# A change to a kernel

A Trainium2 kernel in Tile for eight cores. Each change is traced through the code before it is run; then its result is given, and at the end why.

## The inputs

From the reference program:

~~~python
kernel_name = 'mk_flamingo_gated_d1_seqx_r4_c9df8a'
~~~

The reference program's inputs, by name, type and shape, before any split over the cores:

~~~text
x: bfloat16 [16, 128, 1024]
ctx_4096: bfloat16 [16, 128, 1024]
g_xattn: bfloat16 [1]
g_ffn: bfloat16 [1]
L0_xattn_Wq: bfloat16 [1024, 1024]
L0_xattn_bq: bfloat16 [1024]
L0_xattn_Wk: bfloat16 [1024, 1024]
L0_xattn_bk: bfloat16 [1024]
L0_xattn_Wv: bfloat16 [1024, 1024]
L0_xattn_bv: bfloat16 [1024]
L0_xattn_interference: bfloat16 [16, 4, 4]
L0_xattn_amp: bfloat16 [1]
L0_xattn_Wo: bfloat16 [1024, 1024]
L0_xattn_bo: bfloat16 [1024]
L0_ffn_W_org: bfloat16 [1024, 1024]
L0_ffn_lora_down: bfloat16 [8, 1024, 64]
L0_ffn_lora_up: bfloat16 [8, 64, 1024]
L0_ffn_lora_keys: bfloat16 [8, 128]
L0_ffn_Wq: bfloat16 [128, 1024]
~~~

## The kernel

This version passes the check below.

~~~python
import ml_dtypes
import numpy as np
from concourse import bass, mybir
from concourse.libnrt import (
    PhysicalAddress,
    get_dma_mask_from_physical,
    logical_to_physical_core_id,
)
F32 = mybir.dt.float32
BF = mybir.dt.bfloat16
I32 = mybir.dt.int32
ALU = mybir.AluOpType
ACT = mybir.ActivationFunctionType
AX = mybir.AxisListType
GROUPS = [list(range(8))]
def input_shard_spec():
    a = ("core_a", "core_b", "hbm")
    return {"x": (a, None, None), "ctx_4096": (a, None, None)}
def _consts():
    p = np.arange(128)
    h2, d, i = p // 64, (p // 4) % 16, p % 4
    mask = np.zeros((128, 2, 4, 16))
    for r in range(128):
        mask[r, h2[r], :, d[r]] = 1.0
    delta = np.zeros((128, 4))
    delta[p, i] = 1.0
    rows = np.stack([0.25 * ((p // 16) % 2 == 0), 0.25 * ((p // 16) % 2 == 1)], 1)
    mean = np.full((128, 1), 1.0 / 128)
    wide = np.concatenate([np.eye(128), mask.reshape(128, 128), delta, rows, mean], 1)
    sel = np.stack([(h2 == r // 4) & (i == r % 4) for r in range(8)]).astype(float)
    half = np.zeros((8, 256))
    half[0, 0:64] = 1.0
    half[0, 128 + 64:256] = 1.0
    return wide.astype(ml_dtypes.bfloat16), np.concatenate([sel, half], 1).astype(ml_dtypes.bfloat16)
def kernel(tc, ins, outs):
    nc = tc.nc
    V, S, G, T = nc.vector, nc.scalar, nc.gpsimd, nc.tensor
    out = outs[0]
    wide_np, narrow_np = _consts()
    wide_d = nc.inline_tensor(wide_np, name="cst_wide")
    narrow_d = nc.inline_tensor(narrow_np, name="cst_narrow")
    with (
        tc.sbuf_pool(name="w", bufs=1) as wp,
        tc.sbuf_pool(name="act", bufs=1) as ap,
        tc.sbuf_pool(name="rot", bufs=3) as rp,
        tc.psum_pool(name="ps2", bufs=2) as ps2,
        tc.psum_pool(name="ps1", bufs=4) as ps1,
        tc.manual_schedule(engines={mybir.EngineType.PE, mybir.EngineType.SP, mybir.EngineType.DVE,
                                    mybir.EngineType.Pool, mybir.EngineType.Activation}),
    ):
        x_sb = ap.tile([128, 2, 1024], BF, name="x_sb")
        ctxT = ap.tile([128, 8, 256], BF, name="ctxT")
        WT = {n: wp.tile([128, 8, 1024], BF, name=f"wT_{n}") for n in "kqvo"}
        src = {"k": ins["L0_xattn_Wk"], "q": ins["L0_xattn_Wq"], "v": ins["L0_xattn_Wv"],
               "o": ins["L0_xattn_Wo"], "f": ins["L0_ffn_W_org"]}
        down = wp.tile([128, 8, 8, 64], BF, name="down")
        up = wp.tile([128, 4, 1024], BF, name="up")
        wfqT = wp.tile([128, 8, 128], BF, name="wfqT")
        cst = wp.tile([128, 263], BF, name="cst")
        cst2 = wp.tile([8, 384], BF, name="cst2")
        small = wp.tile([32, 128], BF, name="small")
        i8 = wp.tile([8, 8, 4], BF, name="i8")
        gsc = wp.tile([128, 3], BF, name="gsc")
        bo_b = wp.tile([128, 1024], BF, name="bo_b")
        def wload(n, r0, r1):
            nc.sync.dma_start_transpose(out=WT[n][:, :, r0:r1], in_=src[n][r0:r1, :])
        with nc.allow_non_contiguous_dma(reason="small parameter loads"):
            def cload(b):
                nc.sync.dma_start_transpose(out=ctxT[:, :, b * 128:(b + 1) * 128], in_=ins["ctx_4096"][b])
            cload(0)
            wload("k", 0, 128)
            cload(1)
            wload("k", 128, 256)
            wload("k", 256, 384)
            wload("k", 384, 512)
            nc.sync.dma_start(out=x_sb[:, 0], in_=ins["x"][0])
            wload("k", 512, 640)
            nc.sync.dma_start(out=x_sb[:, 1], in_=ins["x"][1])
            wload("k", 640, 768)
            wload("k", 768, 1024)
            S.dma_start(out=cst[:], in_=wide_d[:, :])
            G.dma_start(
                out=i8[:],
                in_=ins["L0_xattn_interference"][:, :, :].rearrange("(c h) i j -> (h i) c j", h=2))
            G.dma_start(out=cst2[:], in_=narrow_d[:, :])
            for j, n in enumerate(("L0_xattn_bk", "L0_xattn_bq", "L0_xattn_bv")):
                (S if j else G).dma_start(out=small[8 * j:8 * j + 8, :], in_=ins[n][:].rearrange("(a b) -> a b", a=8))
            G.dma_start(out=small[24:32, :], in_=ins["L0_ffn_lora_keys"][:, :])
            for j, n in enumerate(("L0_xattn_amp", "g_xattn", "g_ffn")):
                G.dma_start(out=gsc[:, j:j + 1], in_=ins[n][:].unsqueeze(0).to_broadcast([128, 1]))
            for r in range(0, 1024, 256):
                wload("q", r, r + 256)
                wload("v", r, r + 256)
                if r == 0:
                    nc.sync.dma_start(out=bo_b[:], in_=ins["L0_xattn_bo"][:].unsqueeze(0).to_broadcast([128, 1024]))
            for r in range(0, 1024, 512):
                wload("o", r, r + 512)
            nc.sync.dma_start_transpose(out=wfqT[:], in_=ins["L0_ffn_Wq"][:, :])
            for c in range(8):
                nc.sync.dma_start(
                    out=down[:, c], in_=ins["L0_ffn_lora_down"][:, c * 128:(c + 1) * 128, :].rearrange("e p r -> p e r"))
        WT["f"] = wp.tile([128, 8, 1024], BF, name="wT_f", tag="wT_k")
        for r in range(0, 1024, 512):
            wload("f", r, r + 512)
        nc.sync.dma_start(
            out=up[:], in_=ins["L0_ffn_lora_up"][:, :, :].rearrange("e r o -> (e r) o").rearrange("(j p) o -> p j o", p=128))
        ident = cst[:, 0:128]
        mask4 = cst[:, 128:256]
        delta = cst[:, 256:260]
        rows = cst[:, 260:262]
        mean_col = cst[:, 262:263]
        sel = cst2[:, 0:128]
        half0 = cst2[0:1, 128:256]
        half1 = cst2[0:1, 256:384]
        warm = rp.tile([128, 512], BF, name="warm", tag="warm", bufs=1)
        V.memset(warm[:], 0.0)
        wps = ps2.tile([128, 512], F32, name="wps", tag="big")
        for _ in range(8):
            T.matmul(wps[:], lhsT=warm[:, 0:128], rhs=warm[:], start=True, stop=True)
        sc = ap.tile([128, 3], F32, name="sc")
        nhalf = ap.tile([128, 1], F32, name="nhalf")
        V.memset(nhalf[:], -0.5)
        ones = ap.tile([128, 1], BF, name="ones")
        V.memset(ones[:], 1.0)
        V.tensor_scalar(sc[:, 0:1], gsc[:, 0:1], 0.1, None, op0=ALU.mult)
        tgx, tgf = sc[:, 1:2], sc[:, 2:3]
        rowsf = ap.tile([128, 2], F32, name="rowsf")
        V.tensor_copy(rowsf[:], rows)
        S.activation(sc[:, 1:3], gsc[:, 1:3], ACT.Tanh)
        def stats(st, src_ap, h):
            V.bn_stats(st[:, h], src_ap[:, h * 512:(h + 1) * 512])
        def transpose8(src, evacs):
            for k in range(2):
                tp = ps1.tile([128, 4, 128], BF, name="tp", tag="mm")
                for c in range(4):
                    o = (4 * k + c) * 128
                    T.transpose(tp[:, c], src[:, o:o + 128], ident)
                evacs[k](tp[:], slice(4 * k, 4 * k + 4))
        xT = ap.tile([128, 8, 256], BF, name="xT")
        xns, sts, mvs, rss = {}, {}, {}, {}
        def ln_stats(b, src):
            sts[b] = rp.tile([128, 2, 6], F32, name="st", tag="st")
            for h in range(2):
                stats(sts[b], src, h)
        def ln_rstd(b):
            mvs[b] = rp.tile([128, 2], F32, name="mv", tag="mv")
            V.bn_aggr(mvs[b][:], sts[b][:])
            rss[b] = rp.tile([128, 1], F32, name="rstd", tag="rstd")
            V.tensor_scalar(rss[b][:], mvs[b][:, 1:2], 1e-5, None, op0=ALU.add)
            G.tensor_tensor(out=rss[b][:], in0=rss[b][:], in1=nhalf[:], op=ALU.pow)
        def ln_apply(b, src, dst, h):
            hs = slice(h * 512, (h + 1) * 512)
            V.tensor_scalar(dst[:, hs], src[:, hs], mvs[b][:, 0:1], rss[b][:], op0=ALU.subtract, op1=ALU.mult)
        xb = ap.tile([128, 2, 1024], F32, name="xb")
        bos = ap.tile([128, 1024], F32, name="bos", tag="O")
        def residual():
            G.tensor_scalar(bos[:], bo_b[:], tgx, None, op0=ALU.mult)
            for b in range(2):
                G.tensor_tensor(out=xb[:, b], in0=x_sb[:, b], in1=bos[:], op=ALU.add)
        KT = ap.tile([128, 8, 256], BF, name="KT")
        QP = ap.tile([128, 8, 2, 2, 128], BF, name="QP")
        VV = ap.tile([128, 2, 64, 17], BF, name="VV")
        E = ap.tile([128, 8, 2, 4, 2, 128], BF, name="E")
        G.memset(VV[:, :, :, 16:17], 1.0)
        raws = {}
        def bd_of(c):
            return BD[:, c].rearrange("p h j d -> p (h j d)")
        def proj(n, c, rhs, parts=1):
            ps = ps1.tile([128, 256], F32, name="pr", tag="mm")
            w = 256 // parts
            for k in range(parts):
                for i in range(8):
                    T.matmul(ps[:, k * w:(k + 1) * w], lhsT=WT[n][:, i, c * 128:(c + 1) * 128],
                             rhs=rhs[:, i, k * w:(k + 1) * w], start=(i == 0), stop=(i == 7))
            return ps
        def biased(n, j, c, ps):
            raw = rp.tile([128, 256], BF, name=f"raw_{n}", tag=f"raw_{n}")
            if n == "k":
                S.activation(raw[:], ps[:], ACT.Identity, bias=bias[:, 8 * j + c:8 * j + c + 1])
            else:
                V.tensor_scalar(raw[:], ps[:], bias[:, 8 * j + c:8 * j + c + 1], None, op0=ALU.add)
            raws[n, c] = raw
        def mix_k(c):
            pk = ps1.tile([128, 256], F32, name="pk", tag="mm")
            T.matmul(pk[:], lhsT=bd_of(c), rhs=raws["k", c][:], start=True, stop=True)
            S.copy(KT[:, c], pk[:])
        def mix_q(c):
            pq = ps1.tile([128, 256], F32, name="pq", tag="mm")
            T.matmul(pq[:], lhsT=bd_of(c), rhs=raws["q", c][:], start=True, stop=True)
            pqv = pq[:].rearrange("p (b t) -> p b t", b=2)
            V.tensor_tensor(out=QP[:, c], in0=pqv.unsqueeze(2).to_broadcast([128, 2, 2, 128]),
                            in1=rowsf[:].unsqueeze(1).unsqueeze(3).to_broadcast([128, 2, 2, 128]), op=ALU.mult)
        def mix_v(c):
            pv = ps1.tile([128, 2, 128], F32, name="pv", tag="mm")
            for b in range(2):
                T.matmul(pv[:, b], lhsT=raws["v", c][:, b * 128:(b + 1) * 128], rhs=bd_of(c), start=True, stop=True)
            S.copy(VV[:, :, 8 * c:8 * c + 8, 0:16], pv[:].rearrange("p b (h d) -> p b h d", h=8))
        def scores(c):
            sps = [ps2.tile([128, 2, 512], F32, name="sp", tag="big") for _ in range(2)]
            for g in range(4):
                for b in range(2):
                    T.matmul(
                        sps[g // 2][:, g % 2, b * 256:(b + 1) * 256],
                        lhsT=KT[32 * g:32 * g + 32, c, b * 128:(b + 1) * 128],
                        rhs=QP[32 * g:32 * g + 32, c, b].rearrange("p a t -> p (a t)"),
                        start=True, stop=True)
            for gp in range(2):
                S.activation(E[:, c, :, 2 * gp:2 * gp + 2].rearrange("p b g a t -> p g b (a t)"),
                             sps[gp][:].rearrange("p g (b f) -> p g b f", b=2), ACT.Exp)
        O = ap.tile([128, 2, 1024], BF, name="O")
        OT = ap.tile([128, 8, 2, 128], BF, name="OT")
        rcp = ap.tile([128, 2, 4, 16], F32, name="rcp")
        def attend(p, b):
            po = ps1.tile([128, 16, 17], F32, name="po", tag="mm")
            for hh in range(16):
                c, k = 2 * p + hh // 8, hh % 8
                T.matmul(po[:, hh], lhsT=E[:, c, b, k // 2, k % 2], rhs=VV[:, b, 16 * p + hh],
                         start=True, stop=True)
            V.reciprocal(rcp[:, b, p], po[:, :, 16])
            ov = O[:, b, p * 256:(p + 1) * 256].rearrange("p (h d j) -> p h j d", h=4, d=16)
            V.tensor_tensor(
                out=ov, in0=po[:, :, 0:16].rearrange("p (h j) d -> p h j d", h=4),
                in1=rcp[:, b, p].rearrange("p (h j) -> p h j", h=4).unsqueeze(3).to_broadcast([128, 4, 4, 16]),
                op=ALU.mult)
        def flip(p, b, evac=V.tensor_copy):
            tp = ps1.tile([128, 2, 128], BF, name="tpo", tag="mm")
            for k in range(2):
                o = p * 256 + k * 128
                T.transpose(tp[:, k], O[:, b, o:o + 128], ident)
            evac(OT[:, 2 * p:2 * p + 2, b], tp[:])
        ps0 = proj("k", 0, ctxT, parts=2)
        smT_ps = ps1.tile([128, 32], BF, name="smT_ps", tag="mm")
        T.transpose(smT_ps[:], small[:], ident[0:32, 0:32])
        bias = ap.tile([128, 24], F32, name="bias")
        V.tensor_copy(bias[:], smT_ps[:, 0:24])
        keysT = ap.tile([128, 8], BF, name="keysT")
        V.tensor_copy(keysT[:], smT_ps[:, 24:32])
        t_ps = ps1.tile([128, 8, 4], F32, name="t_ps", tag="mm")
        T.matmul(t_ps[:], lhsT=sel, rhs=i8[:], start=True, stop=True)
        tI = ap.tile([128, 8, 4], BF, name="tI")
        V.scalar_tensor_tensor(
            out=tI[:], in0=t_ps[:], scalar=sc[:, 0:1],
            in1=delta.unsqueeze(1).to_broadcast([128, 8, 4]), op0=ALU.mult, op1=ALU.add)
        BD = wp.tile([128, 8, 2, 4, 16], BF, name="BD")
        m4 = mask4.rearrange("p (h j d) -> p h j d", h=2, j=4)
        for h in range(2):
            V.tensor_tensor(
                out=BD[:, :, h], in0=m4[:, h].unsqueeze(1).to_broadcast([128, 8, 4, 16]),
                in1=tI[:].unsqueeze(3).to_broadcast([128, 8, 4, 16]), op=ALU.mult)
        for c in range(7):
            biased("k", 0, c, ps0 if c == 0 else proj("k", c, ctxT))
            if c >= 2:
                mix_k(c - 2)
            if c in (2, 3):
                b = c - 2
                ln_stats(b, x_sb[:, b])
                ln_rstd(b)
            if c in (3, 4):
                b = c - 3
                xns[b] = rp.tile([128, 1024], BF, name="xn", tag="xn", bufs=2)
                for h in range(2):
                    ln_apply(b, x_sb[:, b], xns[b], h)
            if c in (4, 5):
                b = c - 4
                transpose8(xns[b], [lambda tp, k, b=b: S.copy(xT[:, k, b * 128:(b + 1) * 128], tp)] * 2)
        residual()
        def values(c):
            biased("v", 2, c, proj("v", c, ctxT))
        for c in range(8):
            biased("q", 1, c, proj("q", c, xT))
            if c == 0:
                mix_k(5)
                mix_k(6)
                biased("k", 0, 7, proj("k", 7, ctxT))
            if c == 1:
                mix_k(7)
            if c >= 2:
                mix_v(c - 2)
            if c in (4, 6):
                for b in range(2):
                    attend((c - 4) // 2, b)
            if c in (5, 7):
                for b in range(2):
                    flip((c - 5) // 2, b)
            if c >= 1:
                scores(c - 1)
            if 1 <= c < 7:
                values(c - 1)
            mix_q(c)
        values(6)
        attend(2, 0)
        attend(2, 1)
        scores(7)
        x2 = xb
        y = ap.tile([128, 2, 1024], BF, name="y", tag="xT")
        yT = ap.tile([128, 8, 2, 128], BF, name="yT", tag="ctxT")
        HT = ap.tile([128, 2, 4, 128], BF, name="HT")
        pieces = [(0, 0, 512), (0, 512, 1024)] + [(1, o, o + 256) for o in range(0, 768, 256)]
        pieces += [(1, 768, 896), (1, 896, 1024)]
        obs = {(b, lo): ap.tile([128, hi - lo], BF, name=f"ob{b}_{lo}") for b, lo, hi in pieces}
        land = [wp.tile([128, 8, 1024], BF, name=f"land{n}", tag=f"wT_{n}") for n in "qv"]
        every = [land[b][:, 0:7, lo:hi] for b, lo, hi in pieces]
        pas = {}
        def project(b, h, lo, hi):
            for c in range(lo, hi):
                T.matmul(pas[b, h][:], lhsT=OT[:, c, b], rhs=WT["o"][:, c, h * 512:(h + 1) * 512],
                         start=(c == 0), stop=(c == 7))
        def residue(b, h):
            hs = slice(h * 512, (h + 1) * 512)
            V.scalar_tensor_tensor(out=x2[:, b, hs], in0=pas[b, h][:], scalar=tgx,
                                   in1=xb[:, b, hs], op0=ALU.mult, op1=ALU.add)
        def oproj(b, h, lo, hi):
            if lo == 0:
                pas[b, h] = (ps2 if b else ps1).tile([128, 512], F32, name="pa", tag="big" if b else "mm")
            project(b, h, lo, hi)
        def ln2(b):
            ln_stats(b, x2[:, b])
            ln_rstd(b)
            for h in range(2):
                ln_apply(b, x2[:, b], y[:, b], h)
        flag = rp.tile([1, 1], F32, name="flag", tag="flag", bufs=1)
        def check():
            flat = rcp[:].rearrange("p b g h -> p (b g h)")
            bad = rp.tile([128, 2, 128], BF, name="bad", tag="bad", bufs=1)
            G.tensor_scalar(bad[:, 0], flat, 1e30, None, op0=ALU.is_le)
            G.tensor_scalar(bad[:, 1], flat, 1e-30, None, op0=ALU.is_lt)
            return bad
        def raise_flag(bad):
            pg = ps1.tile([1, 256], F32, name="pg", tag="mm")
            T.matmul(pg[:], lhsT=ones[:], rhs=bad[:].rearrange("p x f -> p (x f)"), start=True, stop=True)
            line = rp.tile([1, 256], BF, name="line", tag="line", bufs=1)
            S.activation(line[:], pg[:], ACT.Copy, accum_out=flag[:])
        def attention_with_max():
            sub = wp.tile([128, 4, 2, 128], F32, name="sub", tag="wT_q")
            pr = wp.tile([128, 4, 2, 128], BF, name="probs", tag="wT_v")
            top = rp.tile([128, 4, 2], F32, name="top", tag="top", bufs=1)
            qs = rp.tile([128, 2, 128], BF, name="qs", tag="qs", bufs=1)
            ks = rp.tile([128, 128], BF, name="ks", tag="ks", bufs=1)
            KTi = KT[:].rearrange("p c (b t) -> p (c b) t", b=2)
            QPi = QP[:].rearrange("p c b a t -> p (c b) a t")
            Ei = E[:].rearrange("p c b g a t -> p (c b) g a t")
            with tc.For_i(0, 16, 1) as i:
                V.tensor_copy(qs[:], QPi[:, bass.ds(i, 1)].rearrange("p x a t -> p (x a) t"))
                V.tensor_copy(ks[:], KTi[:, bass.ds(i, 1)].rearrange("p x t -> p (x t)"))
                sqs = [ps1.tile([128, 2, 128], F32, name="sq", tag="mm") for _ in range(4)]
                for a in range(2):
                    for g in range(4):
                        rows = slice(32 * g, 32 * g + 32)
                        T.matmul(sqs[g][:, a], lhsT=qs[rows, a], rhs=ks[rows], start=True, stop=True)
                for g in range(4):
                    V.tensor_reduce(out=top[:, g], in_=sqs[g][:], axis=AX.X, op=ALU.max)
                    V.tensor_tensor(out=sub[:, g], in0=sqs[g][:], op=ALU.subtract,
                                    in1=top[:, g].unsqueeze(2).to_broadcast([128, 2, 128]))
                S.activation(pr[:].rearrange("p g a k -> p (g a k)"),
                             sub[:].rearrange("p g a k -> p (g a k)"), ACT.Exp)
                pt = ps1.tile([128, 4, 2, 128], BF, name="pt", tag="mm")
                for h in range(8):
                    T.transpose(pt[:, h // 2, h % 2], pr[:, h // 2, h % 2], ident)
                V.tensor_copy(Ei[:, bass.ds(i, 1)].rearrange("p x g a t -> p (x g) a t"), pt[:])
            Ep = E[:].rearrange("p (x c) b g a t -> p x c b g a t", c=2)
            Vp = VV[:].rearrange("p b (x h) d -> p x b h d", h=16)
            Op = O[:].rearrange("p b (x f) -> p x b f", x=4)
            OTp = OT[:].rearrange("p (x k) b t -> p x k b t", k=2)
            with tc.For_i(0, 4, 1) as i:
                x = bass.ds(i, 1)
                for b in range(2):
                    po = ps1.tile([128, 16, 17], F32, name="po", tag="mm")
                    for hh in range(16):
                        T.matmul(po[:, hh], lhsT=Ep[:, x, hh // 8, b, (hh % 8) // 2, hh % 2].rearrange("p x t -> p (x t)"),
                                 rhs=Vp[:, x, b, hh].rearrange("p x d -> p (x d)"), start=True, stop=True)
                    inv = rp.tile([128, 16], F32, name="inv", tag="inv", bufs=1)
                    V.reciprocal(inv[:], po[:, :, 16])
                    V.tensor_tensor(
                        out=Op[:, x, b].rearrange("p x (h d j) -> p (x h) j d", h=4, d=16),
                        in0=po[:, :, 0:16].rearrange("p (h j) d -> p h j d", h=4),
                        in1=inv[:].rearrange("p (h j) -> p h j", h=4).unsqueeze(3).to_broadcast([128, 4, 4, 16]),
                        op=ALU.mult)
                    tp = ps1.tile([128, 2, 128], BF, name="tpo", tag="mm")
                    for k in range(2):
                        T.transpose(tp[:, k], Op[:, x, b, k * 128:(k + 1) * 128].rearrange("p x f -> p (x f)"), ident)
                    V.tensor_copy(OTp[:, x, :, b].rearrange("p x k t -> p (x k) t"), tp[:])
            for b in range(2):
                V.scalar_tensor_tensor(out=xb[:, b], in0=bo_b[:], scalar=tgx, in1=x_sb[:, b],
                                       op0=ALU.mult, op1=ALU.add)
                for h in range(2 - b):
                    if b == 0:
                        pas[b, h] = ps1.tile([128, 512], F32, name="pa", tag="mm")
                    project(b, h, 0, 8)
            for h in range(2):
                residue(0, h)
            ln2(0)
        def ytrans(b):
            transpose8(y[:, b], [lambda tp, k: S.copy(yT[:, k, b], tp), lambda tp, k: V.tensor_copy(yT[:, k, b], tp)])
        mTs, qTs, cfs, phs = {}, {}, {}, {}
        def means(b):
            pm = ps1.tile([128, 8], F32, name="pm", tag="mm")
            for c in range(8):
                T.matmul(pm[:, c:c + 1], lhsT=y[:, b, c * 128:(c + 1) * 128], rhs=mean_col, start=True, stop=True)
            mTs[b] = rp.tile([128, 8], BF, name="mT", tag="mT")
            S.copy(mTs[b][:], pm[:])
        def query(b):
            pq = ps1.tile([128, 1], F32, name="pqf", tag="mm")
            for c in range(8):
                T.matmul(pq[:], lhsT=wfqT[:, c], rhs=mTs[b][:, c:c + 1], start=(c == 0), stop=(c == 7))
            qTs[b] = rp.tile([128, 1], BF, name="qT", tag="qT")
            S.copy(qTs[b][:], pq[:])
        def route(b):
            pe = ps1.tile([1, 8], F32, name="pe", tag="mm")
            T.matmul(pe[:], lhsT=qTs[b][:], rhs=keysT[:], start=True, stop=True)
            mx = rp.tile([1, 4], F32, name="mx", tag="mx")
            V.tensor_reduce(out=mx[:, 0:1], in_=pe[:], axis=AX.X, op=ALU.max)
            isk = float(1.0 / np.sqrt(128.0))
            V.tensor_scalar(mx[:, 1:2], mx[:, 0:1], -isk, None, op0=ALU.mult)
            ex = rp.tile([1, 8], F32, name="ex", tag="ex")
            S.activation(ex[:], pe[:], ACT.Exp, bias=mx[:, 1:2], scale=isk, accum_out=mx[:, 2:3])
            V.reciprocal(mx[:, 3:4], mx[:, 2:3])
            cf = rp.tile([1, 8], BF, name="cf", tag="cf")
            V.tensor_scalar(cf[:], ex[:], mx[:, 3:4], None, op0=ALU.mult)
            cfs[b] = cf
        def hidden(b, lo, hi):
            if lo == 0:
                phs[b] = ps1.tile([128, 4, 128], F32, name="ph", tag="mm")
            ph = phs[b]
            for j in range(lo, hi):
                for c in range(8):
                    T.matmul(ph[:, j], lhsT=down[:, c, 2 * j:2 * j + 2].rearrange("p e r -> p (e r)"),
                             rhs=yT[:, c, b], start=(c == 0), stop=(c == 7))
        def mixing(b):
            pc = ps1.tile([128, 4], F32, name="pc", tag="mm")
            cfv = cfs[b][:].rearrange("p (j t) -> p j t", t=2)
            T.matmul(pc[:], lhsT=half0, rhs=cfv[:, :, 0], start=True, stop=False)
            T.matmul(pc[:], lhsT=half1, rhs=cfv[:, :, 1], start=False, stop=True)
            cfb = rp.tile([128, 4], F32, name="cfb", tag="cfb")
            V.tensor_copy(cfb[:], pc[:])
            V.tensor_tensor(out=HT[:, b], in0=phs[b][:], in1=cfb[:].unsqueeze(2).to_broadcast([128, 4, 128]), op=ALU.mult)
        pfs = {}
        def base(b, lo, hi):
            pfs[b, lo] = ps1.tile([128, hi - lo], F32, name="pf", tag="mm") if hi - lo < 512 else \
                ps2.tile([128, 512], F32, name="pf", tag="big")
            for c in range(8):
                T.matmul(pfs[b, lo][:], lhsT=yT[:, c, b], rhs=WT["f"][:, c, lo:hi], start=(c == 0), stop=False)
        def lift(b, lo, hi):
            ps = pfs[b, lo]
            for j in range(4):
                T.matmul(ps[:], lhsT=HT[:, b, j], rhs=up[:, j, lo:hi], start=False, stop=(j == 3))
            V.scalar_tensor_tensor(out=obs[b, lo][:], in0=ps[:], scalar=tgf,
                                   in1=x2[:, b, lo:hi], op0=ALU.mult, op1=ALU.add)
        mix_v(6)
        values(7)
        flip(2, 0)
        flip(2, 1)
        oproj(0, 0, 0, 2)
        mix_v(7)
        oproj(0, 0, 2, 4)
        attend(3, 0)
        attend(3, 1)
        oproj(0, 0, 4, 6)
        oproj(0, 1, 0, 3)
        flip(3, 0, S.copy)
        oproj(0, 1, 3, 6)
        oproj(0, 0, 6, 8)
        oproj(0, 1, 6, 8)
        bad = check()
        for h in range(2):
            residue(0, h)
        ln2(0)
        flip(3, 1, S.copy)
        oproj(1, 0, 0, 6)
        raise_flag(bad)
        oproj(1, 0, 6, 8)
        unsafe = nc.values_load(flag[:].bitcast(I32), engines=[
            mybir.EngineType.PE, mybir.EngineType.DVE, mybir.EngineType.Activation, mybir.EngineType.Pool,
            mybir.EngineType.SP])
        with tc.If(unsafe, preferred_fallthrough_block=False):
            attention_with_max()
        oproj(1, 1, 0, 5)
        ytrans(0)
        oproj(1, 1, 5, 8)
        means(0)
        for h in range(2):
            residue(1, h)
        ln2(1)
        hidden(0, 0, 2)
        query(0)
        hidden(0, 2, 4)
        route(0)
        base(0, 0, 512)
        ytrans(1)
        mixing(0)
        means(1)
        hidden(1, 0, 2)
        lift(0, 0, 512)
        query(1)
        base(0, 512, 1024)
        route(1)
        lift(0, 512, 1024)
        hidden(1, 2, 4)
        mixing(1)
        for _, lo, hi in pieces[2:]:
            base(1, lo, hi)
            lift(1, lo, hi)
        view = out[:, :, :].rearrange("(r b) p f -> b p r f", b=2)
        with tc.collective(replica_groups=GROUPS, shared_outs=[t[:] for t in land], sems=len(pieces)) as cc:
            for arm in tc.SwitchCoreId([mybir.EngineType.Pool, mybir.EngineType.SP]):
                node, r = arm.node_id_4, arm.logical % 8
                phys = [logical_to_physical_core_id(arm.logical - r + k, node) for k in range(8)]
                mask = [get_dma_mask_from_physical(phys[k], phys[0]) for k in range(8)]
                root = PhysicalAddress.from_phys(phys[0], node_id=node)
                if r == 0:
                    cc.wait_entry_barrier(synchronizes=[t[:] for t in land])
                for i, (b, lo, hi) in enumerate(pieces):
                    if r:
                        cc.remote_dma(every[i][:, r - 1], obs[b, lo][:], remote_sem=cc.sems[i],
                                      pid=root.pnc, routing_id=root.rid, dma_engine_mask=mask[r])
                    else:
                        nc.sync.dma_start(out=view[b, :, 0, lo:hi], in_=obs[b, lo][:])
                        cc.wait_inc(cc.sems[i], sum(m.bit_count() for m in mask[1:]), acquire=[every[i]])
                        nc.sync.dma_start(out=view[b, :, 1:8, lo:hi], in_=every[i])
~~~

## The check

Each version is built for the chip and then run in the instruction-level simulator with its race detector on. The run must end, and the outputs must be finite and agree with the reference within bounds. A version can fail by a data race, a semaphore race, a deadlock, NaN or inf, wrong values, a read of memory that it has not written, or a refusal by the build. The simulator fills memory that was never written with NaN and refuses most reads of bytes that still belong to an earlier tile. Tile gives a tile its slot at its first write; tiles of one tag take their slots in the order in which the code first writes them, while other ready work may be reordered; a deadlock over slots is found when the kernel is built.

## Change 1, to the kernel above

~~~diff
--- before.py
+++ after.py
@@ -217,6 +217,8 @@
                 T.matmul(po[:, hh], lhsT=E[:, c, b, k // 2, k % 2], rhs=VV[:, b, 16 * p + hh],
                          start=True, stop=True)
             V.reciprocal(rcp[:, b, p], po[:, :, 16])
+            if (p, b) == (3, 1):
+                check(V, 3, 4)
             ov = O[:, b, p * 256:(p + 1) * 256].rearrange("p (h d j) -> p h j d", h=4, d=16)
             V.tensor_tensor(
                 out=ov, in0=po[:, :, 0:16].rearrange("p (h j) d -> p h j d", h=4),
@@ -260,8 +262,8 @@
                 xns[b] = rp.tile([128, 1024], BF, name="xn", tag="xn", bufs=2)
                 for h in range(2):
                     ln_apply(b, x_sb[:, b], xns[b], h)
-            if c in (4, 5):
-                b = c - 4
+            if c in (5, 6):
+                b = c - 5
                 transpose8(xns[b], [lambda tp, k, b=b: S.copy(xT[:, k, b * 128:(b + 1) * 128], tp)] * 2)
         residual()
         def values(c):
@@ -319,15 +321,13 @@
             for h in range(2):
                 ln_apply(b, x2[:, b], y[:, b], h)
         flag = rp.tile([1, 1], F32, name="flag", tag="flag", bufs=1)
-        def check():
-            flat = rcp[:].rearrange("p b g h -> p (b g h)")
-            bad = rp.tile([128, 2, 128], BF, name="bad", tag="bad", bufs=1)
-            G.tensor_scalar(bad[:, 0], flat, 1e30, None, op0=ALU.is_le)
-            G.tensor_scalar(bad[:, 1], flat, 1e-30, None, op0=ALU.is_lt)
-            return bad
-        def raise_flag(bad):
+        bad = rp.tile([128, 2, 2, 4, 16], BF, name="bad", tag="bad", bufs=1)
+        def check(eng, lo, hi):
+            eng.tensor_scalar(bad[:, 0, :, lo:hi], rcp[:, :, lo:hi], 1e30, None, op0=ALU.is_gt)
+            eng.tensor_scalar(bad[:, 1, :, lo:hi], rcp[:, :, lo:hi], 1e-30, None, op0=ALU.is_lt)
+        def raise_flag():
             pg = ps1.tile([1, 256], F32, name="pg", tag="mm")
-            T.matmul(pg[:], lhsT=ones[:], rhs=bad[:].rearrange("p x f -> p (x f)"), start=True, stop=True)
+            T.matmul(pg[:], lhsT=ones[:], rhs=bad[:].rearrange("p x b g h -> p (x b g h)"), start=True, stop=True)
             line = rp.tile([1, 256], BF, name="line", tag="line", bufs=1)
             S.activation(line[:], pg[:], ACT.Copy, accum_out=flag[:])
         def attention_with_max():
@@ -342,14 +342,14 @@
             with tc.For_i(0, 16, 1) as i:
                 V.tensor_copy(qs[:], QPi[:, bass.ds(i, 1)].rearrange("p x a t -> p (x a) t"))
                 V.tensor_copy(ks[:], KTi[:, bass.ds(i, 1)].rearrange("p x t -> p (x t)"))
-                sqs = [ps1.tile([128, 2, 128], F32, name="sq", tag="mm") for _ in range(4)]
+                sqs = [ps2.tile([128, 2, 4, 128], F32, name="sq", tag="big") for _ in range(2)]
                 for a in range(2):
                     for g in range(4):
                         rows = slice(32 * g, 32 * g + 32)
-                        T.matmul(sqs[g][:, a], lhsT=qs[rows, a], rhs=ks[rows], start=True, stop=True)
+                        T.matmul(sqs[g // 2][:, g % 2, a], lhsT=qs[rows, a], rhs=ks[rows], start=True, stop=True)
                 for g in range(4):
-                    V.tensor_reduce(out=top[:, g], in_=sqs[g][:], axis=AX.X, op=ALU.max)
-                    V.tensor_tensor(out=sub[:, g], in0=sqs[g][:], op=ALU.subtract,
+                    V.tensor_reduce(out=top[:, g], in_=sqs[g // 2][:, g % 2, 0:2], axis=AX.X, op=ALU.max)
+                    V.tensor_tensor(out=sub[:, g], in0=sqs[g // 2][:, g % 2, 0:2], op=ALU.subtract,
                                     in1=top[:, g].unsqueeze(2).to_broadcast([128, 2, 128]))
                 S.activation(pr[:].rearrange("p g a k -> p (g a k)"),
                              sub[:].rearrange("p g a k -> p (g a k)"), ACT.Exp)
@@ -364,7 +364,7 @@
             with tc.For_i(0, 4, 1) as i:
                 x = bass.ds(i, 1)
                 for b in range(2):
-                    po = ps1.tile([128, 16, 17], F32, name="po", tag="mm")
+                    po = ps2.tile([128, 16, 17], F32, name="po", tag="big")
                     for hh in range(16):
                         T.matmul(po[:, hh], lhsT=Ep[:, x, hh // 8, b, (hh % 8) // 2, hh % 2].rearrange("p x t -> p (x t)"),
                                  rhs=Vp[:, x, b, hh].rearrange("p x d -> p (x d)"), start=True, stop=True)
@@ -379,16 +379,8 @@
                     for k in range(2):
                         T.transpose(tp[:, k], Op[:, x, b, k * 128:(k + 1) * 128].rearrange("p x f -> p (x f)"), ident)
                     V.tensor_copy(OTp[:, x, :, b].rearrange("p x k t -> p (x k) t"), tp[:])
-            for b in range(2):
-                V.scalar_tensor_tensor(out=xb[:, b], in0=bo_b[:], scalar=tgx, in1=x_sb[:, b],
-                                       op0=ALU.mult, op1=ALU.add)
-                for h in range(2 - b):
-                    if b == 0:
-                        pas[b, h] = ps1.tile([128, 512], F32, name="pa", tag="mm")
-                    project(b, h, 0, 8)
             for h in range(2):
-                residue(0, h)
-            ln2(0)
+                project(0, h, 0, 6)
         def ytrans(b):
             transpose8(y[:, b], [lambda tp, k: S.copy(yT[:, k, b], tp), lambda tp, k: V.tensor_copy(yT[:, k, b], tp)])
         mTs, qTs, cfs, phs = {}, {}, {}, {}
@@ -452,49 +444,52 @@
         oproj(0, 0, 0, 2)
         mix_v(7)
         oproj(0, 0, 2, 4)
+        check(G, 0, 3)
         attend(3, 0)
         attend(3, 1)
         oproj(0, 0, 4, 6)
-        oproj(0, 1, 0, 3)
+        raise_flag()
+        oproj(0, 1, 0, 6)
         flip(3, 0, S.copy)
-        oproj(0, 1, 3, 6)
-        oproj(0, 0, 6, 8)
-        oproj(0, 1, 6, 8)
-        bad = check()
-        for h in range(2):
-            residue(0, h)
-        ln2(0)
-        flip(3, 1, S.copy)
-        oproj(1, 0, 0, 6)
-        raise_flag(bad)
-        oproj(1, 0, 6, 8)
         unsafe = nc.values_load(flag[:].bitcast(I32), engines=[
             mybir.EngineType.PE, mybir.EngineType.DVE, mybir.EngineType.Activation, mybir.EngineType.Pool,
             mybir.EngineType.SP])
         with tc.If(unsafe, preferred_fallthrough_block=False):
             attention_with_max()
-        oproj(1, 1, 0, 5)
+        oproj(1, 0, 0, 3)
+        oproj(0, 0, 6, 8)
+        oproj(0, 1, 6, 8)
+        for h in range(2):
+            residue(0, h)
+        ln2(0)
+        flip(3, 1, S.copy)
+        oproj(1, 0, 3, 6)
+        oproj(1, 1, 0, 6)
+        oproj(1, 0, 6, 8)
+        oproj(1, 1, 6, 7)
+        means(0)
         ytrans(0)
-        oproj(1, 1, 5, 8)
-        means(0)
+        oproj(1, 1, 7, 8)
+        query(0)
+        hidden(0, 0, 1)
+        route(0)
         for h in range(2):
             residue(1, h)
-        ln2(1)
-        hidden(0, 0, 2)
-        query(0)
-        hidden(0, 2, 4)
-        route(0)
+        ln_stats(1, x2[:, 1])
+        ln_rstd(1)
+        hidden(0, 1, 4)
+        mixing(0)
+        for h in range(2):
+            ln_apply(1, x2[:, 1], y[:, 1], h)
         base(0, 0, 512)
+        lift(0, 0, 512)
+        means(1)
         ytrans(1)
-        mixing(0)
-        means(1)
-        hidden(1, 0, 2)
-        lift(0, 0, 512)
+        base(0, 512, 1024)
         query(1)
-        base(0, 512, 1024)
+        lift(0, 512, 1024)
         route(1)
-        lift(0, 512, 1024)
-        hidden(1, 2, 4)
+        hidden(1, 0, 4)
         mixing(1)
         for _, lo, hi in pieces[2:]:
             base(1, lo, hi)
~~~

### Trace

1. The hunks, in order.
   - `attend`: adds `check(V, 3, 4)` after the reciprocal of (3,1). Touches `rcp`, `bad`.
   - K loop: `transpose8` moves from c = 4,5 to c = 5,6. Touches `xT`, tag "mm".
   - `check`/`raise_flag`: `bad` becomes one [128,2,2,4,16] tile, and `is_le` becomes `is_gt`.
   - Fallback scores: `sq` moves from four "mm" tiles to two [128,2,4,128] "big" tiles.
   - Fallback `po`: moves to "big".
   - Fallback tail: loses the `xb` rebuild, the residue, the LN and the projection for b=1. Keeps `project(0, h, 0, 6)`.
   - Main order: the flag is raised earlier, the `If` comes before residue and LN, and the later stages are permuted.

2. Does `check` exist when `attend` calls it? The first call with (3,1) stands after `def check` and after `bad = rp.tile(...)`. Earlier `attend` calls fail the `if`, so the closure is never looked up unbound.

3. Is all of `bad` written before the ones-matmul reads it? `check(G, 0, 3)` writes x=0,1, b=0,1, g=0..2, which is 2·2·3·16 = 192 elements. `check(V, 3, 4)` writes 2·2·1·16 = 64. The sum of 256 is the `pg` width. `rcp[:, :, 0:3]` comes from `attend` with p=0,1,2, all before the G call. `rcp[:, 0, 3]` is written by attend(3,0), and `rcp[:, 1, 3]` by the reciprocal one line above the V call. Input and output shapes match ([128,2,3,16] and [128,2,1,16]). Pool touches only SBUF. V reading its own reciprocal needs a semaphore, since DRAIN is no visibility fence; Tile derives it from the tile access.

4. What does the comparison change mean? Before, every ordinary `rcp` satisfied `<= 1e30`, so `pg` held about 128 in half its columns, the flag was non-zero and the fallback always ran. Now an ordinary reciprocal gives 0 in both tests, `accum_out` is 0.0, its int bits are 0, and the `If` is skipped. A zero sum gives inf, caught by `is_gt`; an infinite sum gives 0, caught by `is_lt`. The fast results are therefore final for the first time, and need their own trace.

5. Fast path against fallback. `scores(c)`: lhsT is `KT[32g.., c, keys]`, rhs is `QP[..., (a t)]`, so the output is [key, a, query] and lands in `E[:, c, b, g, a, t]`. The fallback computes [query, key], transposes with `pt[:, h // 2, h % 2]`, and writes the same (g, a, t) place. The denominator is column 16 of `VV`, set to 1.0. `attend` and the fallback use the same `(h d j)` view. `residual()` gives x + tgx·bo in `xb` and `residue` adds tgx·pa, equal to what the removed `scalar_tensor_tensor` rebuilt. Row tiles g=0..3 write `sps[g//2]` bank g%2: four distinct banks. Unshifted exp differs from the shifted one only by a factor that cancels, unless it leaves range, which the flag tests.

6. Is the removed `xb` rebuild missed when the fallback runs? `x2 = xb` is overwritten only by `residue`, and both `residue(0, h)` calls now stand after the `If`. `xb` is still intact there, and `y` is not yet written.

7. Partial sums across the `If`. Before it, `oproj(0, 0, ...)` covers c=0..5 and `oproj(0, 1, 0, 6)` the same. If taken, `project(0, h, 0, 6)` restarts both with `start` at c=0 in the same tiles. After it both run 6..7 without `start`. Each `pa` fills its own 2 KiB bank, so no other `first_mm` clears its bits. The count is 8 chunks on either path. `flip(3, 0)` fills OT[6:8, b=0] before the `If`; `flip(3, 1)` fills b=1 after it, before `oproj(1, 1, 6, 7)` and `oproj(1, 0, 6, 8)`.

8. PSUM slots at the `If`. The "mm" tag has 4: pa00 and pa01 are held, leaving two for `pt` or `tp`. The old four `sq` tiles could not fit beside them; the new ones are in "big". There each slot is 2 banks (4 KiB) and `sq` is 1024·4 = 4096 B. `pas[1, 0]` is now allocated after the `If`, and the `sp` tiles of `scores(7)` are freed by their Exp. So both big slots are free, no cycle.

9. Bank rule for `sq`: index g%2 has stride 4·128 fp32 = 2 KiB, so g=0,1,2,3 use four banks, with a=0,1 inside one bank from the same row tile. PSUM requires different row tiles to keep from accessing one bank at the same time (the Trainium skill, "PSUM — Partial Sum Buffer"). They do. The second `start` clears bits, not the data of a=0.

10. Moved transposes. c=5 gives b=0 and c=6 gives b=1; `range(7)` reaches 6. `xns[0]` is made at c=3 and `xns[1]` at c=4, with bufs=2, so both survive. `xT` is complete before `proj("q", 0, xT)`.

11. Run of the tail on PE and V. `oproj(1,0)` takes big slot A and `oproj(1,1)` slot B, both finished by `oproj(1, 1, 7, 8)`. V then does `residue(1, 0)` and `residue(1, 1)`, freeing A and B; `base(0, 0, 512)` and `base(0, 512, 1024)` follow on PE. Does V wait for something PE holds behind V? `route(0)` on V needs `pe`, issued before. `mixing(0)` needs `phs[0]` (j=0, then 1..3, all four) and `cfs[0]`; both precede it. `lift(0, 0, 512)` needs HT[:,0] from `mixing(0)`, earlier on V. `means(1)` needs y[:,1] from `ln_apply`, queued on V before the lift's output op. No loop of waits.

12. Names in the tail. `query(0)` follows `means(0)`, `query(1)` follows `means(1)`, and `route(1)` and `hidden(1, 0, 4)` precede `mixing(1)`. Splitting `ln2(1)` keeps `mvs` and `rss` live until `ln_apply`; their tags have 3 slots and no later LN intervenes. Mid-tail "mm" use: ph held, plus one or two of pqf, pe, pc, tp, at most three.

13. Tag sharing: `sub` and `probs` in wT_q and wT_v are first written in the `If`, after `values(7)` and the last q projection, and `land` is written after them, the order as before. `bad` remains 512 B per partition.

14. Weighing. No certain fault appears. The riskiest new access is the restart and continuation of pa00/pa01 across the conditional, where `project(0, h, 0, 6)` matches the chunks done outside and `oproj(0, 0, 6, 8)` and `oproj(0, 1, 6, 8)` come after it. The residual risk is the skipped branch, now the ordinary one, and the range of the unshifted exp on the drawn inputs, which the lines do not print. The forecast is that the version passes.

Verdict before the run: it passes the check (chance of passing: 82 in 100).

### Result

The version passed the check.

## Why change 1 passed

A near version deadlocked:

~~~text
concourse.bass_interp.DeadlockException: Deadlock detected!
Tile po_996 (needed by I-984, BassTileLoopBlock from kernel.py::364) is waiting for a slot of tag 'mm' of pool 'ps1' (bufs=4); only 2 of that tag's slots are held (by pa_860, pa_917), but this control-flow block can't start until as many are free as its body uses.
If the tiles on a line above must be live at the same time, raise bufs= for their tag or give some of them another tag.
Core 0, ins I-1044, InstMatmult from kernel.py::308 deadlocked waiting for instruction I-1019, InstTensorCopy from kernel.py::381 to complete in instruction I-1044
[cut]
~~~

From that version to this one:

~~~diff
--- before.py
+++ after.py
@@ -324,5 +324,5 @@
         bad = rp.tile([128, 2, 2, 4, 16], BF, name="bad", tag="bad", bufs=1)
         def check(eng, lo, hi):
-            eng.tensor_scalar(bad[:, 0, :, lo:hi], rcp[:, :, lo:hi], 1e30, None, op0=ALU.is_le)
+            eng.tensor_scalar(bad[:, 0, :, lo:hi], rcp[:, :, lo:hi], 1e30, None, op0=ALU.is_gt)
             eng.tensor_scalar(bad[:, 1, :, lo:hi], rcp[:, :, lo:hi], 1e-30, None, op0=ALU.is_lt)
         def raise_flag():
@@ -365,5 +365,5 @@
                 x = bass.ds(i, 1)
                 for b in range(2):
-                    po = ps1.tile([128, 16, 17], F32, name="po", tag="mm")
+                    po = ps2.tile([128, 16, 17], F32, name="po", tag="big")
                     for hh in range(16):
                         T.matmul(po[:, hh], lhsT=Ep[:, x, hh // 8, b, (hh % 8) // 2, hh % 2].rearrange("p x t -> p (x t)"),
~~~

The place most likely to break is slot supply for the fallback loops. Before the `If`, `oproj(0, 0, ...)` and `oproj(0, 1, 0, 6)` hold two of the four "mm" slots. Their releasing reads, `residue(0, h)`, now stand after the `If`, so two slots are free inside it.

The message gives the deciding rule for this loop, none of whose own tiles holds a slot yet: this control-flow block cannot start until as many slots of tag 'mm' are free as its body uses.

In the near version, the second loop's body allocated `po` and `tp` from "mm" for both values of `b`: four `tile()` calls against two free slots. How many of those the builder counts is not printed, but the message shows that it exceeds two. The loop waited for `pa_860` and `pa_917`. Those tiles cannot be released until `project` in the fallback has run, and its matmul I-1044 waits for the copy I-1019, whose source line is the `OTp` copy in that loop.

`po = ps2.tile([128, 16, 17], F32, name="po", tag="big")` leaves two `tp` calls on "mm" and puts two `po` calls on "big". Both big slots can be freed: Exp reads the `sp` tiles before the `If`, the `sq` tiles belong to the earlier loop, and `pas[1, 0]` comes later. The first loop uses one `pt` on "mm" and two `sq` on "big". The other differing line, `is_le` to `is_gt`, allocates nothing and frees nothing, so it does not bear on this deadlock; it only decides whether ordinary values raise the flag.

On a chip. No chip run of this version is shown, and a pass in the simulator leaves that open.

The trace in hindsight. The forecast was right. Step 8 decided it: two "mm" slots held, `sq` in "big", `pas[1, 0]` after the `If`. It closed only part of the risk. It left `po` out of the count and did not state that a loop needs the slots of its whole body before it starts. Step 14 then ranked the restarted sums in pa00 and pa01 as the riskiest point.



The result settles slot supply and, in the simulator, the value doubt of step 14. The fallback's run-time values on inputs that raise the flag are not shown by this result. No step rested on left-out lines.

To carry over. When tiles are kept live across an `If` that contains loops, count for each pool tag the slots held outside against the slots each whole loop body uses, because in the near version the loop, none of whose own tiles held a slot yet, could not start until that many were free.
